# A change to a kernel

A Trainium2 kernel in raw Bass. Each change is traced through the code before it is run; then its result is given, and at the end why.

## The inputs

From the reference program:

~~~python
kernel_name = 'mk_metaformer_d1_conv_nhwc512_r4_04e763'
~~~

The reference program's inputs, by name, type and shape:

~~~text
x: float32 [4, 32, 49, 128]
L0_conv_Wq: float32 [128, 128]
L0_conv_Wk: float32 [128, 128]
L0_conv_Wv: float32 [128, 128]
L0_conv_Wp: float32 [128, 128]
L0_conv_bp: float32 [128]
L0_conv_wq: float32 []
L0_conv_wk: float32 []
L0_conv_wv: float32 []
L0_conv_wa: float32 []
L0_conv_wp: float32 []
L0_ffn_Wg: float32 [128, 8]
L0_ffn_W1: float32 [8, 128, 512]
L0_ffn_b1: float32 [8, 512]
L0_ffn_W2: float32 [8, 512, 128]
L0_ffn_b2: float32 [8, 128]
~~~

## The kernel

This version passes the check below. Parts that the changes do not touch are left out, as marked.

~~~python
from contextlib import ExitStack
import concourse.bass as bass
from concourse import mybir
ALU = mybir.AluOpType
ACT = mybir.ActivationFunctionType
AX = mybir.AxisListType
F32 = mybir.dt.float32
BF16 = mybir.dt.bfloat16
F32R = mybir.dt.float32r
I32 = mybir.dt.int32
F16 = mybir.dt.float16
class Steps:
    def __init__(self, engine, semaphore):
        self.engine, self.semaphore, self.base, self.count = engine, semaphore, 0, 0
    def mark(self, instruction):
        instruction.then_inc(self.semaphore, 1)
        self.count += 1
        return self.count
    def wait(self, mark):
        self.engine.wait_ge(self.semaphore, self.base + mark)
def metaformer_block(nc, x, Wq, Wk, Wv, Wp, bp, lif_w, Wg, W1, b1, W2, b2, out):
    T, B, N, C = x.shape
    TB = T * B
    E, _, HID = W1.shape
    HB = HID // 128
    HEADS = 8
    D = C // HEADS
    NPAD = 64
    PAIRS = TB // 2
    LN1_EPS, LN2_EPS, GATE_EPS = 1e-6, 1e-5, 1e-6
    TOK = TB * N
    TILES = TOK // 128
    R = 7
    G = TILES // R
# ... lines 35 to 41 stand in the diff
    W = R * 128
    GATE_CUTS = [0, 7, 15, 23, 30, 36, 39, 42, 45, TILES]
    GR = max(b - a for a, b in zip(GATE_CUTS, GATE_CUTS[1:]))
# ... lines 45 to 51 stand in the diff
    HALVES = ROWS // 128
    CAP = TOK + ROWS
    PIECES = 2 * TOK // ROWS + E - 1
    PIECES += -PIECES % 4
    PAYLOAD = C + 2
# ... lines 57 to 65 left out
    GATES = len(GATED)
# ... lines 67 to 75 left out
    def norm2_block(g):
        return (128 * GATED[g][1] - 1) // BC
    norm1_slot = {g: max(W * g // BC - 2, 0) if g else -1 for g in range(G)}
    norm2_slot = {g: norm2_block(g) + LAG + 1 for g in range(GATES)}
# ... lines 80 to 83 left out
    def norms(slot):
        return ([(0, g) for g in range(G) if norm1_slot[g] == slot]
                + [(1, g) for g in range(GATES) if norm2_slot[g] == slot])
# ... lines 87 to 95 stand in the diff
                early = turns + early
            else:
                late += turns
        return early, late
# ... lines 100 to 102 left out
    norm_rank = {x: i for i, x in enumerate(norm_order)}
    item_rank, ring = {}, {}
    for s in range(-1, END):
        ring[s] = ring_items(s)
        for it in ring[s][0] + ring[s][1]:
            item_rank[it] = len(item_rank)
    ctx = ExitStack()
    with ctx:
        def sb(name, shape, dt=F32):
            return ctx.enter_context(nc.sbuf_tensor(name, shape, dt))
        def sem(name):
            return ctx.enter_context(nc.semaphore(name))
        PS = ctx.enter_context(nc.psum_tensor("PS", [128, 8, 512], F32))
        RING, KVT_BANK, KV_BANK, Y_BANK, GATE_BANK, OUT_BANK = 0, 2, 3, 5, 6, 7
# ... lines 117 to 128 stand in the diff
        y_turned = [sb(f"y_turned{i}", [128, 1, YROWS], F16) for i in range(2)]
        HY = [sb(f"HY{i}", [128, BC]) for i in range(2)]
        VY = sb("VY", [128, BT, BC])
        ysp = [sb(f"ysp{i}", [128, BC], BF16) for i in range(2)]
        no_rows = sb("no_rows", [BLOCKS, (YROWS - BC) * C], F16)
        osp = sb("osp", [128, TOK], BF16)
        mask = sb("mask", [128, HEADS, D])
        identf = sb("identf", [128, 128])
# ... lines 137 to 143 stand in the diff
        bsg = sb("bsg", [128, 1])
# ... lines 145 to 150 stand in the diff
        Wg_s = sb("Wg_s", [128, E])
        W2_s = sb("W2_s", [128, E, HB, C])
        b1r = sb("b1r", [E * HB, 128])
        b1c = sb("b1c", [128, E * HB])
        b2b = sb("b2b", [128, E, C])
        rank = sb("rank", [128, E])
        score = sb("score", [128, TILES, 2])
        XG = [sb(f"XG{i}", [128, GR, PAYLOAD]) for i in range(SENDING)]
# ... lines 159 to 169 left out
        before = sb("before", [128, 128], BF16)
# ... lines 171 to 182 left out
        region_end = sb("region_end", [128, E], I32)
        rows_in = [sb(f"rows_in{i}", [128, HALVES, PAYLOAD]) for i in range(DEEP)]
        target = [sb(f"target{i}", [128, HALVES], I32) for i in range(DEEP)]
# ... lines 186 to 192 stand in the diff
        passed = spare[:, 0:2 * PIECES * E].rearrange("p (k j e) -> p k j e", k=2, e=E)
        tally = spare[:, 2 * PIECES * E:2 * PIECES * E + E * COUNTS].rearrange("p (e m) -> p e m", e=E)
        W1_s = H_all[:].rearrange("p i w s n -> p (i w s n)")[:, 0:E * HID].rearrange("p (e h) -> p e h", e=E)
        y_rows = nc.dram_tensor("y_rows", (BLOCKS * YROWS, C), F16, kind="Internal").ap()
        shares = ([xT[:, i * 2 * W:(i + 1) * 2 * W] for i in range(3)]
                  + [W1_s.rearrange("p e h -> p (e h)")[:, i * 2 * W:(i + 1) * 2 * W] for i in range(2)]
                  + [W2_s[:].rearrange("p e b c -> p (e b c)")[:, i * 2 * W:(i + 1) * 2 * W] for i in range(2)])
        shares = [a.rearrange("p (n k c) -> p n k c", k=2, c=C) for a in shares]
        by_expert = nc.dram_tensor("by_expert", (E * CAP + ROWS, PAYLOAD), F32, kind="Internal").ap()
        by_token = nc.dram_tensor("by_token", (2 * TOK, C), F32, kind="Internal").ap()
# ... lines 203 to 214 left out
        w_ready = sem("w_ready")
# ... lines 216 to 220 left out
        token_ready = sem("token_ready")
        xn_ready = sem("xn_ready")
        xt_turned = sem("xt_turned")
# ... lines 224 to 229 stand in the diff
        kv_masked = sem("kv_masked")
        y_done = sem("y_done")
        y_copied = sem("y_copied")
# ... lines 233 to 238 left out
        osp_ready = sem("osp_ready")
# ... lines 240 to 273 left out
        def _(sp):
            load_x = lambda g: sp.dma_start(X[:, R * g:R * g + R, :], x_v[:, R * g:R * g + R, :])
            load_x(0).then_inc(x_in[0], 16)
            sp.wait_ge(w_in, 16 * 7)
            for g in range(1, G):
                load_x(g).then_inc(x_in[g], 16)
            sp.dma_start(W2_s[:], W2.rearrange("e (b h) c -> h e b c", h=128)).then_inc(ffn_in, 16)
            sp.dma_start(b1r[:], b1.rearrange("e (b h) -> (e b) h", h=128)).then_inc(ffn_in, 16)
            sp.dma_start(b2b[:], b2.rearrange("e c -> (e c)").partition_broadcast(128)
                         .rearrange("p (e c) -> p e c", c=C)).then_inc(ffn_in, 16)
            sp.wait_ge(no_rows_set, 1)
            with nc.allow_non_contiguous_dma(reason="the rows between two blocks"):
# ... lines 286 to 291 stand in the diff
                with nc.allow_non_contiguous_dma(reason="a channel's tokens of one image"):
                    sp.dma_start(block[0:BC, :].rearrange("r c -> (r c)").rearrange("(b c n) -> c b n", b=SB, n=N),
                                 y_cols[i % 2][:]).then_inc(y_out[i % 2], 16)
                sp.wait_ge(y_out[i % 2], 16 * (i // 2 + 1))
                if i >= 2:
# ... lines 297 to 304 stand in the diff
            for e in range(E // 2):
                end = sp.value_load(region_end[0:1, e:e + 1], min_val=e * CAP, max_val=e * CAP + TOK)
                sp.dma_start(by_expert[bass.ds(end, ROWS), :].rearrange("(p a) c -> p a c", a=HALVES),
                             pad_src).then_inc(padded, 16)
            sp.wait_ge(pieces_ready, 1)
            sp.wait_ge(padded, 16 * (E + 1))
            for i in range(SENDING):
                last = max(g for g in range(GATES) if g % SENDING == i)
                sp.wait_ge(scattered[i], sent_until(last + SENDING))
            for j in range(PIECES):
                start = sp.value_load(piece_start[0:1, j:j + 1], min_val=0, max_val=E * CAP)
                sp.wait_ge(piece_read, j + 1)
                sp.dma_start(rows_in[j % DEEP][:], by_expert[bass.ds(start, ROWS), :]
                             .rearrange("(p a) c -> p a c", a=HALVES)).then_inc(piece_in[j % DEEP], 16)
            for b in range(DEEP):
                sp.wait_ge(rows_sent[b], 16 * HALVES * (PIECES // DEEP))
            sp.wait_ge(down_done, PIECES + AHEAD)
            for g in range(G):
                sp.dma_start(shares[g], by_token_v[:, R * g:R * g + R]).then_inc(shares_in[g], 16)
            for g in range(G):
                sp.wait_ge(out_ready, g + 1)
                sp.dma_start(out_v[:, R * g:R * g + R, :], X[:, R * g:R * g + R, :]).then_inc(stored, 16)
            sp.wait_ge(stored, 16 * G)
        @block.gpsimd
        def _(pool):
            steps = Steps(pool, pools)
            steps.mark(pool.memset(ones[:], 1.0))
            steps.mark(pool.memset(spikes[0][:, :, :, N:NPAD], 0.0))
            steps.mark(pool.memset(spikes[1][:, :, :, N:NPAD], 0.0))
            pool.memset(no_rows[:], 0.0).then_inc(no_rows_set, 1)
            steps.wait(3)
# ... lines 336 to 338 left out
            pool.affine_select(out=identb[:], in_=one, compare_op=ALU.is_equal, fill=0.0, base=0,
# ... lines 340 to 344 left out
            steps.wait(m)
# ... lines 346 to 350 left out
            pool.affine_select(out=before[:], in_=one, compare_op=ALU.is_ge, fill=0.0, base=-1,
                               pattern=[[1, 128]], channel_multiplier=-1).then_inc(consts, 1)
            pool.affine_select(out=upto[:], in_=ones[:, 0:E * E].rearrange("p (e f) -> p e f", f=E),
                               compare_op=ALU.is_ge, fill=0.0, base=0, pattern=[[1, E], [-1, E]],
# ... lines 355 to 360 left out
            m = steps.mark(pool.memset(pad_rows[:], 0.0))
            steps.wait(m)
            pool.memset(pad_rows[:, :, C:C + 1], SKIPPED).then_inc(consts, 1)
# ... lines 364 to 377 left out
            for j in range(PIECES):
# ... lines 379 to 381 left out
                pool.sem_inc(rows_taken, 1)
                for a in range(HALVES):
                    pool.indirect_dma_start(by_token, bass.IndirectOffsetOnAxis(
                        ap=target[b][:, a:a + 1], axis=0), rows_out[b][:, a, :], None,
                        bounds_check=last_row, oob_is_err=False).then_inc(rows_sent[b], 16)
        NCONST = 13
# ... lines 388 to 394 stand in the diff
                act.dma_start(Wg_s[:], Wg).then_inc(w_in, 16)
            act.wait_ge(w_in, 16 * 7)
            nc.scalar.activation(sg[:], lw[:], ACT.Exp, scale=-1.0).then_inc(lw_exp, 1)
            def spread(phase, g):
                act.wait_ge(var_ready, norm_rank[phase, g] + 1)
                cols = slice(*tiles(phase, g))
                nc.scalar.activation(ln[:, phase, 4, cols], ln[:, phase, 3, cols], ACT.Sqrt,
                                     bias=(lneps1, lneps2)[phase][:], scale=1.0 / C).then_inc(std_ready, 1)
            def normalise(phase, g):
# ... lines 404 to 406 left out
                elif g >= SENDING:
# ... lines 408 to 410 left out
                for n in range(k0, k1):
                    dst = XG[g % SENDING][:, n - k0, 0:C] if phase else XN[:, n - k0, :]
                    m = nc.scalar.activation(dst, X[:, n, :], ACT.Identity, scale=ln[:, phase, 5, n:n + 1],
                                             bias=ln[:, phase, 1, n:n + 1])
                m.then_inc(xn_ready, 1)
            def copy_item(item):
                kind, w, b, c = item
                n = item_rank[item]
                act.wait_ge(ring_done, n + 1)
                bank = PS[:, RING + n % 2, :]
                if kind == "turn":
                    k0, k1 = turn_cuts(w, b)[c]
# ... lines 423 to 443 stand in the diff
                    act.wait_ge(consts, NCONST)
                act.wait_ge(kv_done, i + 1)
                if i >= 2:
                    act.wait_ge(y_done, i - 1)
                for head in range(HEADS):
                    cols = slice(head * D, head * D + D)
                    src = PS[:, KV_BANK:KV_BANK + 2, :].rearrange("p h (i c) -> p h i c", i=4)[:, :, :, cols]
                    dst = KV[i % 2][:].rearrange("p i h c -> p h i c")[:, :, :, cols]
                    m = nc.scalar.activation(dst, src, ACT.Copy, scale=mask[:, head, 0:1])
                m.then_inc(kv_masked, 1)
            def copy_y(i):
                act.wait_ge(y_done, i + 1)
                if i >= 2:
                    act.wait_ge(y_out[i % 2], 16 * (i // 2))
                nc.scalar.activation(y_cols[i % 2][:].rearrange("p b n -> p (b n)"), PS[:, Y_BANK, 0:BC],
                                     ACT.Copy, scale=D ** -0.5).then_inc(y_copied, 1)
            def gate_exponents():
                act.wait_ge(gate_in, GATES)
                nc.scalar.activation(below[:], below[:], ACT.Exp).then_inc(gate_exp, 1)
                nc.scalar.activation(below2[:, 1], below2[:, 0], ACT.Exp).then_inc(gate_exp, 1)
            for slot in range(-1, END):
# ... lines 465 to 473 stand in the diff
                    copy_item(it)
                if 1 <= slot <= BLOCKS:
# ... lines 476 to 481 left out
                if 1 <= slot <= BLOCKS:
# ... lines 483 to 498 left out
            def gelu(j, b):
                e = expert_on_act(j)
                act.wait_ge(down_done, j + 1)
                for hb in range(HB):
                    act.wait_ge(up_done, HB * (j + AHEAD) + hb + 1)
                    nc.scalar.activation(hid[b][:, hb, :], PS[:, hb, 0:ROWS], ACT.Gelu,
                                         bias=b1c[:, bass.ds(e * HB + hb, 1)]).then_inc(gelu_done, 1)
            def set_w2(j, b):
                e = expert_on_act(j)
                act.wait_ge(down_done, j + 1)
                nc.scalar.activation(w2_now[b],
                                     W2_s[:].rearrange("p e b c -> p (e b c)")[:, bass.ds(e * HB * C, HB * C)],
                                     ACT.Copy).then_inc(w2_set, 1)
# ... lines 512 to 518 left out
            for g in range(G):
                act.wait_ge(shares_in[g], 16)
                for r in range(R):
                    n = R * g + r
                    m = nc.scalar.activation(shares[g][:, r, 1, :], shares[g][:, r, 1, :], ACT.Copy,
                                             scale=score[:, n, 1:2])
                m.then_inc(second_weighed, 1)
        @block.vector
        def _(v):
            steps = Steps(v, dve)
            do = steps.mark
            do(v.memset(lneps1[:], LN1_EPS))
            do(v.memset(lneps2[:], LN2_EPS))
            def chain(ins):
                steps.wait(do(ins))
            norm_mark = {}
            def norm_stats(phase, g, stage):
# ... lines 536 to 538 left out
                if stage == 0:
                    steps.wait(row_stats_step[0])
# ... lines 541 to 545 left out
                elif stage == 3:
                    steps.wait(norm_mark["gap"])
                    norm_mark["gap"] = do(v.tensor_tensor(l[:, 1, :], l[:, 1, :], l[:, 1, :], ALU.mult))
                elif stage == 4:
                    steps.wait(norm_mark["sum"])
                    norm_mark["mean"] = do(v.tensor_scalar(l[:, 0, :], l[:, 0, :], 0.5, None, ALU.mult))
                elif stage == 5:
                    steps.wait(max(norm_mark["gap"], norm_mark["squares"]))
                    v.scalar_tensor_tensor(l[:, 3, :], l[:, 1, :], C / 4.0, l[:, 2, :], ALU.mult,
                                           ALU.add).then_inc(var_ready, 1)
            row_stats_step = [0]
            def row_stats(rows):
                for k in rows:
                    row_stats_step[0] = do(v.bn_stats(stats[:, k, :], X[:, k, :]))
            def norm_stage(slot, point):
                for phase, g in norms(slot):
                    k0, k1 = tiles(phase, g)
                    if point == RESIDUAL_AT:
                        if phase:
                            add_residual(g)
                        else:
                            v.wait_ge(x_in[g], 16)
                    if STATS_AT <= point < NORM_AT:
                        share = -(-(k1 - k0) // (NORM_AT - STATS_AT))
                        first = k0 + share * (point - STATS_AT)
                        row_stats(range(min(first, k1), min(first + share, k1)))
                    norm_stats(phase, g, point - NORM_AT)
                    norm_spread(phase, g, point - SPREAD_AT)
            def spike_y(i, stage):
                state = VY[:, i % BT, :]
                first, last = i < BT, i >= BLOCKS - BT
                y = y_turned[i % 2][:, 0, 0:BC]
                potential = y if first else HY[i % 2][:]
                if stage == 0:
                    v.wait_ge(y_back[i % 2], 16 * (i // 2 + 1))
                    if not first:
# ... lines 582 to 588 stand in the diff
                    m.then_inc(ysp_ready, 1)
                    if last:
                        v.wait_ge(ysp_ready, i + 1)
                        v.sem_inc(hy_used, 1)
                elif not last:
                    v.scalar_tensor_tensor(state, potential, y_fires[:], potential, ALU.is_lt, ALU.mult
                                           ).then_inc(hy_used, 1)
            y_step = [0]
            def norm_spread(phase, g, stage):
# ... lines 598 to 602 left out
                elif stage == 1:
                    v.wait_ge(rstd_ready, norm_rank[phase, g] + 1)
                    if (phase, g) in ON_SCALAR:
                        v.scalar_tensor_tensor(l[:, 1, :], l[:, 0, :], -1.0, l[:, 5, :], ALU.mult,
                                               ALU.mult).then_inc(shift_ready, 1)
                elif stage == 2 and phase:
                    if g >= SENDING:
                        v.wait_ge(scattered[g % SENDING], sent_until(g))
                    v.tensor_copy(XG[g % SENDING][:, 0:k1 - k0, C], twice_token[:, k0:k1]).then_inc(token_ready, 1)
            def add_residual(g):
# ... lines 613 to 616 left out
                v.tensor_tensor(rows, PS[:, OUT_BANK, :].bitcast(BF16)[:, 0:128 * (k1 - k0)], rows,
                                ALU.add).then_inc(res_added, 1)
                v.wait_ge(res_added, g + 1)
            small = PS[:, GATE_BANK, 0:(GR + 1) * E].rearrange("p (r e) -> p r e", e=E)
            bc = lambda a: a.unsqueeze(2).to_broadcast([128, a.shape[1], E])
            gate_mark = {}
            def choose(g, stage):
# ... lines 624 to 630 left out
                after = lambda *names: steps.wait(max(gate_mark[n] for n in names))
# ... lines 632 to 664 left out
                elif stage == 11:
                    after("hit2")
                    v.tensor_tensor(chosen[:, 0:n, :], hit1, hit2, ALU.add).then_inc(chosen_ready, 1)
                    v.memset(chosen[:, n, :], 0.0).then_inc(chosen_ready, 1)
                elif stage == 12:
                    if g >= SENDING:
                        v.wait_ge(scattered[g % SENDING], sent_until(g))
                    v.tensor_copy(XG[g % SENDING][:, 0:n, C + 1], r1).then_inc(first_ready, 1)
            def rank_rows(g, stage):
# ... lines 674 to 676 left out
                after = lambda *names: steps.wait(max(gate_mark[n] for n in names))
# ... lines 678 to 686 left out
                elif stage == 2:
                    gate_mark["at2"] = do(v.tensor_tensor(t2, t, hit2, ALU.mult))
                elif stage == 3:
# ... lines 690 to 692 left out
                    with nc.allow_low_precision(reason="whole numbers below 2 ** 24"):
                        v.tensor_reduce(place[g % SENDING][:, 0, 0:n], d2, AX.X, ALU.add).then_inc(place_ready, 1)
                elif stage == 4:
                    after("at2")
                    with nc.allow_low_precision(reason="whole numbers below 2 ** 24"):
                        v.tensor_reduce(place[g % SENDING][:, 1, 0:n], t2, AX.X, ALU.add).then_inc(place_ready, 1)
                elif stage == 5:
                    v.tensor_tensor(filled[:], small[:, n, :], filled[:], ALU.add).then_inc(filled_ready, 1)
            def gate_shares():
                v.wait_ge(gate_exp, 2)
                e2, den = below2[:, 1], below2[:, 2]
                chain(v.tensor_reduce(den, below[:], AX.X, ALU.add))
                chain(v.scalar_tensor_tensor(den, den, GATE_EPS, e2, ALU.mult, ALU.add))
                chain(v.tensor_scalar(den, den, 1.0, None, ALU.add))
                chain(v.reciprocal(score[:, :, 0], den))
                chain(v.tensor_tensor(score[:, :, 1], e2, score[:, :, 0], ALU.mult))
                v.sem_inc(shares_ready, 1)
            def gate_stage(slot, point):
                for g in gate_group(slot, 2):
                    rank_rows(g, point)
                for g in gate_group(slot, 1):
                    choose(g, point - CHOOSE_FROM)
            def first_norm():
# ... lines 716 to 719 left out
                v.wait_ge(lw_exp, 1)
                chain(v.tensor_scalar(osg[:], sg[:], 1.0, None, ALU.add))
                do(v.tensor_copy(y_fires[:], osg[:, 3:4]))
# ... lines 723 to 728 stand in the diff
                for k in range(R):
                    m = v.tensor_scalar(XN[:, k, :], X[:, k, :], ln[:, 0, 0, k:k + 1], ln[:, 0, 5, k:k + 1],
                                        ALU.subtract, ALU.mult)
                    if k < R - 1:
# ... lines 733 to 749 stand in the diff
                v.wait_ge(wp_split, 1)
            v.sem_inc(piece_read, DEEP)
            v.sem_inc(rows_ready, AHEAD)
            first_norm()
            prepare_states()
            v.wait_ge(consts, NCONST)
# ... lines 756 to 807 stand in the diff
                        gate_stage(slot, point)
                if slot == 0:
                    split_wp()
            v.wait_ge(filled_ready, GATES)
            chain(v.tensor_copy(region_end[:], filled[:]))
            v.sem_inc(region_ready, 1)
            spread_to = lambda a, n: a.unsqueeze(1).to_broadcast([128, n, E])
            chain(v.tensor_tensor(count1[:, 0], filled[:], region[:], ALU.subtract))
            chain(v.tensor_tensor(tally, counts_at[:].unsqueeze(1).to_broadcast([128, E, COUNTS]),
                                  count1[:, 0].unsqueeze(2).to_broadcast([128, E, COUNTS]), ALU.is_lt))
            chain(v.tensor_reduce(count1[:, 1], tally, AX.X, ALU.add))
            chain(v.tensor_tensor(tally[:, :, 0:E], upto[:], spread_to(count1[:, 1], E), ALU.mult))
            chain(v.tensor_reduce(count1[:, 2], tally[:, :, 0:E], AX.X, ALU.add))
            chain(v.tensor_scalar(count1[:, 3], count1[:, 1], -float(ROWS), float(CAP), ALU.mult, ALU.add))
            chain(v.tensor_tensor(passed[:, 0], piece_no[:].unsqueeze(2).to_broadcast([128, PIECES, E]),
                                  spread_to(count1[:, 2], PIECES), ALU.is_ge))
            chain(v.tensor_reduce(piece_f[:, 0], passed[:, 0], AX.X, ALU.add))
            chain(v.tensor_scalar(piece_f[:, 0], piece_f[:, 0], E - 1.0, None, ALU.min))
            chain(v.tensor_scalar(piece_rank[:], piece_f[:, 0], -1.0, float(E), ALU.mult, ALU.add))
            chain(v.tensor_copy(piece_expert[:], piece_f[:, 0]))
            chain(v.tensor_tensor(passed[:, 1], passed[:, 0], spread_to(count1[:, 3], PIECES), ALU.mult))
            chain(v.tensor_reduce(piece_f[:, 1], passed[:, 1], AX.X, ALU.add))
            chain(v.scalar_tensor_tensor(piece_f[:, 1], piece_no[:], float(ROWS), piece_f[:, 1], ALU.mult, ALU.add))
            chain(v.tensor_scalar(piece_start[:], piece_f[:, 1], float(E * CAP), None, ALU.min))
# ... lines 832 to 834 left out
            v.tensor_copy(b1c[:], PS[:, 1, 0:E * HB]).then_inc(pieces_ready, 1)
            v.wait_ge(pieces_ready, 1)
            def set_up(j, b):
                e = v.value_load(piece_expert[0:1, j:j + 1], min_val=0, max_val=E - 1)
                w1 = W1_s.rearrange("p e h -> p (e h)")[:, bass.ds(e * HID, HID)]
                rows = PS[:, 6 + b % 2, 0:ROWS]
                v.wait_ge(up_done, HB * (j + 1))
# ... lines 842 to 845 left out
                v.tensor_tensor(w1_low[b % 2][:], w1, w1_high[b % 2][:].bitcast(F32), ALU.subtract).then_inc(w1_set, 1)
                v.wait_ge(piece_copied, 2 * j + 1)
                v.tensor_tensor(rows_low[b % 2][:], rows, rows_high[b % 2][:].bitcast(F32),
                                ALU.subtract).then_inc(piece_copied, 1)
            def set_target(j, b, n):
# ... lines 851 to 853 left out
                v.scalar_tensor_tensor(target[b][:], rows_in[b][:, :, C + 1], piece_rank[:, j:j + 1],
                                       rows_in[b][:, :, C], ALU.not_equal, ALU.add).then_inc(piece_read, 1)
            def add_b2(j, b):
                e = v.value_load(piece_expert[0:1, j:j + 1], min_val=0, max_val=E - 1)
                v.wait_ge(down_done, AHEAD + j + 1)
                b2_e = b2b[:].rearrange("p e c -> p (e c)")[:, bass.ds(e * C, C)]
                v.tensor_tensor(rows_out[b], PS[:, 4 + b % 2, 0:ROWS].rearrange("p (a c) -> p a c", a=HALVES),
                                b2_e.unsqueeze(1).to_broadcast([128, HALVES, C]), ALU.add).then_inc(rows_ready, 1)
# ... lines 862 to 874 left out
            for g in range(G):
                v.wait_ge(shares_in[g], 16)
                rows = X[:, R * g:R * g + R, :]
                for r in range(R):
                    n = R * g + r
                    m = do(v.scalar_tensor_tensor(X[:, n, :], shares[g][:, r, 0, :], score[:, n, 0:1], X[:, n, :],
                                                  ALU.mult, ALU.add))
                steps.wait(m)
                v.wait_ge(second_weighed, g + 1)
                v.tensor_tensor(rows, rows, shares[g][:, :, 1, :], ALU.add).then_inc(out_ready, 1)
        @block.tensor
        def _(pe):
            pe.wait_ge(consts, NCONST)
            pe.wait_ge(w_in, 16 * 7)
            for i in range(4):
                m = pe.transpose(PS[:, 0, i * 128:i * 128 + 128], wrow[:, i, :], identf[:])
            m.then_inc(w_turned, 1)
            pe.wait_ge(w_ready, 1)
            def ring_item(item):
                kind, w, b, c = item
                n = item_rank[item]
                bank = PS[:, RING + n % 2, :]
                if n >= 2:
                    pe.wait_ge(ring_copied, n - 1)
                if kind == "turn":
                    first = tiles(w, b)[0]
                    k0, k1 = (k - first for k in turn_cuts(w, b)[c])
                    src = XG[b % SENDING] if w else XN
                    pe.wait_ge(xn_ready, norm_rank[w, b] + 1)
                    for r in range(k0, k1):
                        m = pe.transpose(bank[:, (r - k0) * 128:(r - k0) * 128 + 128], src[:, r, 0:C], identf[:])
                    m.then_inc(ring_done, 1)
# ... lines 907 to 935 stand in the diff
                if i:
                    pe.wait_ge(kv_masked, i)
                for a in range(4):
                    for par in range(2):
                        rows = slice(64 * par, 64 * par + N)
                        m = pe.matmul(PS[:, KV_BANK + par, a * 128:a * 128 + 128], KVT[i % 2][rows, 0, a, :],
                                      KVT[i % 2][rows, 1, a, :], start=True, stop=True)
# ... lines 943 to 956 stand in the diff
                for k in range(k0, k1):
                    m = pe.transpose(PS[:, OUT_BANK, :].bitcast(BF16)[:, (k - k0) * 128:(k - k0) * 128 + 128],
                                     osp[:, k * 128:k * 128 + 128], identb[:])
                m.then_inc(osp_turned, 1)
            small = PS[:, GATE_BANK, 0:(GR + 1) * E].rearrange("p (r e) -> p r e", e=E)
            def logits(g):
                pe.wait_ge(ring_copied, item_rank[last_turn(1, g)] + 1)
# ... lines 964 to 966 left out
                for n in range(k0, k1):
                    m = pe.matmul(small[:, n - k0, :], xT[:, n * 128:n * 128 + 128], Wg_s[:], start=True, stop=True)
# ... lines 969 to 977 left out
            pe.sem_inc(up_done, AHEAD * HB)
            pe.sem_inc(down_done, AHEAD)
            for slot in range(-1, END):
# ... lines 981 to 983 left out
                if 1 <= slot <= BLOCKS:
# ... lines 985 to 988 left out
                if 1 <= slot <= BLOCKS:
# ... lines 990 to 1001 left out
            pe.wait_ge(ring_copied, len(item_rank))
            pe.transpose(PS[:, 1, 0:E * HB], b1r[:], identf[0:E * HB, 0:E * HB]).then_inc(w_turned, 1)
# ... lines 1004 to 1008 left out
            def up(j, b, after_first=True):
                pe.wait_ge(w1_set, 2 * j + 2)
                pe.wait_ge(piece_copied, 2 * j + 2)
                for hb in range(HB):
                    if after_first:
                        pe.wait_ge(gelu_done, HB * (j - 1) + hb + 1)
# ... lines 1015 to 1019 left out
                    pe.matmul(PS[:, hb, 0:ROWS], low, rows, start=False, stop=True).then_inc(up_done, 1)
            def down(j, b):
                pe.wait_ge(w2_set, j + 1)
                pe.wait_ge(rows_ready, j + 1)
                pe.wait_ge(gelu_done, HB * (j + 1))
# ... lines 1025 to 1043 left out
def kernel(**inputs):
# ... lines 1045 to 1052 left out
    for name in _INS:
        a = np.ascontiguousarray(inputs[name])
        arrays[f"in_{name}"] = a
        args.append(nc.dram_tensor(f"in_{name}", a.shape, mb.dt.from_np(a.dtype), kind="ExternalInput").ap())
# ... lines 1057 to 1060 left out
~~~

## The check

Each version is built for the chip and then run in the instruction-level simulator with its race detector on. The run must end, and the outputs must be finite and agree with the reference within bounds. A version can fail by a data race, a semaphore race, a deadlock, NaN or inf, wrong values, a read of memory that it has not written, or a refusal by the build. The simulator fills memory that was never written with NaN and refuses most reads of bytes that still belong to an earlier tile.

## Change 1, to the kernel above

~~~diff
--- before.py
+++ after.py
@@ -35,7 +35,11 @@
     SB = 8
     BLOCKS = TB // SB
     BC = SB * N
-    LAG = 3
+    LAG = 4
+    TAIL = BLOCKS - LAG
+    GROUPS = 4
+    CL = C // GROUPS
+    KP, VP, QP, OP = 0, CL, 2 * CL, 3 * CL
     Y_BEHIND = 2
     SLOTS = BLOCKS + LAG
     assert C == 128 and TB == 128 and HID % 128 == 0 and TOK % (128 * R) == 0 and N <= NPAD and BC <= 512
@@ -45,7 +49,7 @@
     BT = BLOCKS // T
     CHOOSE_FROM = 11
     YROWS = BC + -BC % 16
-    Y_AT = 4
+    Y_AT = 6
     RESIDUAL_AT, STATS_AT, NORM_AT, SPREAD_AT = 1, 2, 6, 13
     ROWS = 256
     SENDING = 5
@@ -87,9 +91,9 @@
     def ring_items(slot):
         early, late = [], []
         if slot + 1 < BLOCKS:
-            early += [("qkv", w, slot + 1, 0) for w in range(3)]
-        if 0 <= slot + 1 - LAG < BLOCKS:
-            late.append(("qkv", 3, slot + 1 - LAG, 0))
+            early += [("qkv", j, slot + 1, 0) for j in range(GROUPS)]
+        if 0 <= slot - Y_BEHIND < BLOCKS:
+            late.append(("out", 0, slot - Y_BEHIND, 0))
         for phase, g in norms(slot):
             turns = [("turn", phase, g, c) for c in range(len(turn_cuts(phase, g)))]
             if slot < 0:
@@ -117,12 +121,13 @@
         X = sb("X", [128, TILES, C])
         XN = sb("XN", [128, R, C])
         xT = sb("xT", [128, TOK])
-        spikes = [sb(f"spikes{i}", [128, 3, SB, NPAD], BF16) for i in range(2)]
-        H_all = sb("H_all", [128, 3, 4, SB, N])
+        spikes = [sb(f"spikes{i}", [128, GROUPS, SB, NPAD], BF16) for i in range(2)]
+        q_spikes = [sb(f"q_spikes{i}", [128, SB, NPAD], BF16) for i in range(2)]
+        H_all = sb("H_all", [128, 3, GROUPS, SB, N])
         H = [H_all[:, i] for i in range(3)]
-        U = sb("U", [128, 4, N])
-        VV = sb("VV", [128, 4, N])
-        OM = sb("OM", [128, 4, N])
+        VV = sb("VV", [128, GROUPS, N])
+        VN = sb("VN", [128, N])
+        o_cols = [sb(f"o_cols{i}", [128, BC]) for i in range(2)]
         KVT = [sb(f"KVT{i}", [128, 2, 4, 128], BF16) for i in range(2)]
         KV = [sb(f"KV{i}", [128, 4, 2, 128], BF16) for i in range(2)]
         y_cols = [sb(f"y_cols{i}", [128, SB, N], F16) for i in range(2)]
@@ -137,7 +142,8 @@
         identb = sb("identb", [128, 128], BF16)
         ones = sb("ones", [128, 128])
         wrow = sb("wrow", [128, 4, C])
-        wT = sb("wT", [128, 4, C])
+        wT = sb("wT", [128, GROUPS, 3, CL])
+        WpT = sb("WpT", [128, C])
         wpT = sb("wpT", [128, 3, C], BF16)
         wres = VY[:].rearrange("p n b -> p (n b)")[:, 0:2 * C].rearrange("p (a b) -> p a b", a=2)
         bp_c = sb("bp_c", [128, 1])
@@ -145,6 +151,8 @@
         lw = sb("lw", [128, 5])
         sg = sb("sg", [128, 5])
         osg = sb("osg", [128, 5])
+        part_sg = sb("part_sg", [128, 1])
+        part_osg = sb("part_osg", [128, 1])
         y_fires = sb("y_fires", [128, 1])
         stats = sb("stats", [128, TILES, 6])
         ln = sb("ln", [128, 2, 6, TILES])
@@ -186,7 +194,7 @@
         lneps1 = sb("lneps1", [128, 1])
         lneps2 = sb("lneps2", [128, 1])
         hid = [sb(f"hid{i}", [128, HB, ROWS]) for i in range(2)]
-        w2_now = [sb(f"w2_now{i}", [128, HB * C])[:] for i in range(2)]
+        w2_now = [a[:].rearrange("p w a c -> p (w a c)").bitcast(F32) for a in KVT]
         rows_out = [osp[:].bitcast(F32)[:, i * ROWS:(i + 1) * ROWS].rearrange("p (a c) -> p a c", a=HALVES)
                     for i in range(DEEP)]
         spare = VY[:].rearrange("p n b -> p (n b)")
@@ -224,6 +232,12 @@
         ring_done = sem("ring_done")
         ring_copied = sem("ring_copied")
         block_done = sem("block_done")
+        q_in = [sem(f"q_in{i}") for i in range(2)]
+        o_copied = sem("o_copied")
+        o_in = [sem(f"o_in{i}") for i in range(2)]
+        osp_in = [sem(f"osp_in{i}") for i in range(2)]
+        v_done = sem("v_done")
+        v_in = sem("v_in")
         kvt_turned = sem("kvt_turned")
         kvt_copied = sem("kvt_copied")
         kv_done = sem("kv_done")
@@ -286,6 +300,24 @@
                 sp.dma_start(y_rows.rearrange("(i r) c -> i (r c)", r=YROWS)[:, BC * C:YROWS * C],
                              no_rows[:]).then_inc(rows_padded, 16)
             sp.wait_ge(rows_padded, 16)
+            by_channel = lambda a: a.rearrange("(j p) n -> p j n", p=CL)
+            def move_q(i):
+                sp.wait_ge(block_done, i + 1)
+                if i >= 2:
+                    sp.wait_ge(y_done, i - 1)
+                sp.dma_start(by_channel(q_spikes[i % 2][:].rearrange("p s n -> p (s n)")),
+                             spikes[i % 2][QP:QP + CL].rearrange("p j s n -> p j (s n)")).then_inc(q_in[i % 2], 16)
+            def move_osp(ob):
+                src = spikes[(ob + LAG) % 2]
+                with nc.allow_non_contiguous_dma(reason="an image's spikes without padding"):
+                    for j in range(GROUPS):
+                        sp.dma_start(osp[CL * j:CL * j + CL, BC * ob:BC * ob + BC].rearrange("p (s n) -> p s n", n=N),
+                                     src[OP:OP + CL, j, :, 0:N]).then_inc(osp_in[ob % 2], 16)
+            def move_out(ob):
+                sp.wait_ge(o_copied, ob + 1)
+                sp.wait_ge(block_done, ob + LAG - 2)
+                sp.dma_start(H[(ob + LAG) % 3][OP:OP + CL].rearrange("p j s n -> p j (s n)"),
+                             by_channel(o_cols[ob % 2][:])).then_inc(o_in[ob % 2], 16)
             def reshape_y(i):
                 block = y_rows[i * YROWS:i * YROWS + YROWS, :]
                 sp.wait_ge(y_copied, i + 1)
@@ -297,8 +329,13 @@
                     sp.wait_ge(hy_used, i - 1)
                 sp.dma_start_transpose(y_turned[i % 2][:], block).then_inc(y_back[i % 2], 16)
             for i in range(BLOCKS):
+                move_q(i)
+                if i >= LAG:
+                    move_osp(i - LAG)
+                if 0 <= i - Y_BEHIND < TAIL:
+                    move_out(i - Y_BEHIND)
                 reshape_y(i)
-            sp.wait_ge(osp_ready, BLOCKS)
+            sp.wait_ge(osp_ready, BLOCKS - TAIL)
             sp.dma_start(W1_s, W1.rearrange("e c h -> c e h")).then_inc(w1_in, 16)
             sp.wait_ge(region_ready, 1)
             pad_src = pad_rows[:]
@@ -388,7 +425,7 @@
         @block.scalar
         def _(act):
             with nc.allow_non_contiguous_dma(reason="a column of biases"):
-                for i, w in enumerate((Wq, Wk, Wv, Wp)):
+                for i, w in enumerate((Wk, Wv, Wq, Wp)):
                     act.dma_start(wrow[:, i, :], w).then_inc(w_in, 16)
                 act.dma_start(lw[:], lif_w.partition_broadcast(128)).then_inc(w_in, 16)
                 act.dma_start(bp_c[:], bp.rearrange("(c a) -> c a", a=1)).then_inc(w_in, 16)
@@ -423,21 +460,30 @@
                     nc.scalar.activation(xT[:, 128 * k0:128 * k1], bank[:, 0:128 * (k1 - k0)],
                                          ACT.Copy).then_inc(ring_copied, 1)
                     return
-                slot = b + (LAG if w == 3 else 0)
-                if slot >= 3:
-                    act.wait_ge(block_done, slot - 2)
-                dst = H[slot % 3][:, w].rearrange("p s n -> p (s n)")
                 src = bank[:, 0:BC]
-                if w == 3:
+                if kind == "out":
+                    if b >= TAIL:
+                        act.wait_ge(block_done, b + LAG - 2)
+                        dst = H[(b + LAG) % 3][:, 0].rearrange("p s n -> p (s n)")
+                    else:
+                        if b >= 2:
+                            act.wait_ge(o_in[b % 2], 16 * (b // 2))
+                        dst = o_cols[b % 2][:]
                     nc.scalar.activation(dst, src, ACT.Identity, scale=sg[:, 4:5],
                                          bias=bsg[:, 0:1]).then_inc(ring_copied, 1)
-                else:
-                    nc.scalar.activation(dst, src, ACT.Copy, scale=sg[:, w:w + 1]).then_inc(ring_copied, 1)
+                    act.wait_ge(ring_copied, n + 1)
+                    act.sem_inc(o_copied, 1)
+                    return
+                if b >= 3:
+                    act.wait_ge(block_done, b - 2)
+                nc.scalar.activation(H[b % 3][0:OP, w].rearrange("p s n -> p (s n)"), src[0:OP], ACT.Copy,
+                                     scale=part_sg[0:OP]).then_inc(ring_copied, 1)
             def copy_kvt(i):
                 act.wait_ge(kvt_turned, i + 1)
                 if i >= 2:
                     act.wait_ge(kv_done, i - 1)
-                nc.scalar.activation(KVT[i % 2][:].rearrange("p w a c -> p (w a c)"), PS[:, KVT_BANK, :].bitcast(BF16),
+                nc.scalar.activation(KVT[i % 2][:].rearrange("p w a (j c) -> p (a j) w c", c=CL),
+                                     PS[:, KVT_BANK, :].bitcast(BF16).rearrange("p (r w c) -> p r w c", w=2, c=CL),
                                      ACT.Copy).then_inc(kvt_copied, 1)
             def mask_kv(i):
                 if i == 0:
@@ -465,9 +511,14 @@
                 if slot < 0:
                     spread(0, 0)
                     act.wait_ge(w_turned, 1)
-                    nc.scalar.activation(wT[:].rearrange("p a c -> p (a c)"), PS[:, 0, :],
+                    nc.scalar.activation(wT[:].rearrange("p j w c -> p w j c"),
+                                         PS[:, 0, 0:3 * C].rearrange("p (w j c) -> p w j c", w=3, c=CL),
                                          ACT.Copy).then_inc(w_ready, 1)
+                    nc.scalar.activation(WpT[:], PS[:, 0, 3 * C:4 * C], ACT.Copy).then_inc(w_ready, 1)
                     act.wait_ge(sg_ready, 1)
+                if slot == BLOCKS:
+                    act.wait_ge(v_done, 1)
+                    act.dma_start(VN[:].rearrange("(j p) n -> p j n", p=CL), VV[OP:OP + CL]).then_inc(v_in, 16)
                 if 1 <= slot <= BLOCKS:
                     copy_kvt(slot - 1)
                 for it in ring[slot][0][:1]:
@@ -582,7 +633,7 @@
                         y_step[0] = do(v.scalar_tensor_tensor(potential, state, osg[:, 3:4], y, ALU.mult, ALU.add))
                 elif stage == 1:
                     if i >= 2:
-                        v.wait_ge(ring_done, item_rank["qkv", 3, i - 2, 0] + 1)
+                        v.wait_ge(ring_done, item_rank["out", 0, i - 2, 0] + 1)
                     if not first:
                         steps.wait(y_step[0])
                     m = v.tensor_scalar(ysp[i % 2][:], potential, y_fires[:], None, ALU.is_ge)
@@ -723,6 +774,10 @@
                 chain(v.reciprocal(sg[:], osg[:]))
                 chain(v.tensor_scalar(osg[:], sg[:], -1.0, 1.0, ALU.mult, ALU.add))
                 v.wait_ge(w_in, 16 * 7)
+                for at, col in ((KP, 1), (VP, 2), (QP, 0), (OP, 4)):
+                    do(v.tensor_copy(part_sg[at:at + CL], sg[at:at + CL, col:col + 1]))
+                    do(v.tensor_copy(part_osg[at:at + CL], osg[at:at + CL, col:col + 1]))
+                v.wait_ge(dve, steps.count)
                 v.tensor_tensor(bsg[:], bp_c[:], sg[:, 4:5], ALU.mult).then_inc(sg_ready, 1)
                 norm_spread(0, 0, 0)
                 norm_spread(0, 0, 1)
@@ -733,17 +788,12 @@
                         do(m)
                 m.then_inc(xn_ready, 1)
             def prepare_states():
-                do(v.memset(OM[:], 1.0))
-                do(v.memset(U[:], 0.0))
-                steps.wait(steps.count)
-                for w, col in enumerate((0, 1, 2, 4)):
-                    do(v.tensor_scalar(OM[:, w, :], OM[:, w, :], osg[:, col:col + 1], None, ALU.mult))
+                do(v.memset(VV[:], 0.0))
                 steps.wait(steps.count)
             def split_wp():
-                v.wait_ge(w_ready, 1)
-                WpT = wT[:, 3, :]
-                chain(v.tensor_copy(wpT[:, 0, :], WpT))
-                chain(v.tensor_tensor(wres[:, 0, :], WpT, wpT[:, 0, :], ALU.subtract))
+                v.wait_ge(w_ready, 2)
+                chain(v.tensor_copy(wpT[:, 0, :], WpT[:]))
+                chain(v.tensor_tensor(wres[:, 0, :], WpT[:], wpT[:, 0, :], ALU.subtract))
                 chain(v.tensor_copy(wpT[:, 1, :], wres[:, 0, :]))
                 chain(v.tensor_tensor(wres[:, 1, :], wres[:, 0, :], wpT[:, 1, :], ALU.subtract))
                 v.tensor_copy(wpT[:, 2, :], wres[:, 1, :]).then_inc(wp_split, 1)
@@ -756,52 +806,50 @@
             chain(v.tensor_copy(filled[:], region[:]))
             for slot in range(END):
                 if slot < SLOTS:
-                    lo = 0 if slot < BLOCKS else 3
-                    hi = 4 if slot >= LAG else 3
-                    h, cur = H[slot % 3], slice(lo, hi)
-                    last = ("qkv", 3, slot - LAG, 0) if slot >= LAG else ("qkv", 2, slot, 0)
-                    v.wait_ge(ring_copied, item_rank[last] + 1)
+                    ob = slot - LAG
+                    h = H[slot % 3]
+                    if slot < BLOCKS:
+                        parts = 128 if ob >= 0 else OP
+                        state, decay = VV[0:parts], part_osg[0:parts]
+                        at = lambda st: h[0:parts, :, st, :]
+                        v.wait_ge(ring_copied, item_rank["qkv", GROUPS - 1, slot, 0] + 1)
+                        if ob >= 0:
+                            v.wait_ge(o_in[ob % 2], 16 * (ob // 2 + 1))
+                    else:
+                        state, decay = VN[:], osg[:, 4:5]
+                        at = lambda st: h[:, 0, st, :]
+                        v.wait_ge(ring_copied, item_rank["out", 0, ob, 0] + 1)
+                        v.wait_ge(v_in, 16)
                     for st in range(SB):
-                        if slot < BLOCKS:
-                            m = do(v.tensor_tensor(h[:, cur, st, :], U[:, cur, :], h[:, cur, st, :], ALU.add))
-                        else:
-                            m = do(v.scalar_tensor_tensor(h[:, 3, st, :], VV[:, 3, :], osg[:, 4:5], h[:, 3, st, :],
-                                                          ALU.mult, ALU.add))
+                        m = do(v.scalar_tensor_tensor(at(st), state, decay, at(st), ALU.mult, ALU.add))
                         y_turn = st == Y_AT and 0 <= slot - Y_BEHIND < BLOCKS
                         norm_stage(slot, 3 * st)
                         gate_stage(slot, 3 * st)
                         if y_turn:
                             spike_y(slot - Y_BEHIND, 0)
                         steps.wait(m)
-                        m = do(v.scalar_tensor_tensor(VV[:, cur, :], h[:, cur, st, :], 1.0,
-                                                      h[:, cur, st, :], ALU.is_lt, ALU.mult))
-                        norm_stage(slot, 3 * st + 1)
-                        gate_stage(slot, 3 * st + 1)
-                        if y_turn:
-                            spike_y(slot - Y_BEHIND, 1)
+                        m = do(v.scalar_tensor_tensor(state, at(st), 1.0, at(st), ALU.is_lt, ALU.mult))
+                        for point in (3 * st + 1, 3 * st + 2):
+                            norm_stage(slot, point)
+                            gate_stage(slot, point)
+                            if y_turn:
+                                spike_y(slot - Y_BEHIND, point - 3 * st)
                         steps.wait(m)
-                        if slot < BLOCKS:
-                            m = do(v.tensor_tensor(U[:, cur, :], VV[:, cur, :], OM[:, cur, :], ALU.mult))
-                        norm_stage(slot, 3 * st + 2)
-                        gate_stage(slot, 3 * st + 2)
-                        if y_turn:
-                            spike_y(slot - Y_BEHIND, 2)
-                        steps.wait(m)
+                    if slot == BLOCKS - 1:
+                        v.sem_inc(v_done, 1)
                     if slot < BLOCKS:
                         if slot >= 2:
-                            v.wait_ge(y_done, slot - 1)
-                        out_s = spikes[slot % 2][:, :, :, 0:N]
-                        m = v.tensor_scalar(out_s, h[:, 0:3, :, :], 1.0, None,
-                                            ALU.is_ge)
-                        m.then_inc(block_done, 1)
-                    if slot >= LAG:
-                        ob = slot - LAG
-                        m = v.tensor_scalar(osp[:, BC * ob:BC * ob + BC],
-                                            h[:, 3].rearrange("p s n -> p (s n)"), 1.0, None, ALU.is_ge)
-                        m.then_inc(osp_ready, 1)
-                        if slot >= BLOCKS:
-                            v.wait_ge(osp_ready, ob + 1)
-                            v.sem_inc(block_done, 1)
+                            v.wait_ge(kvt_turned, slot - 1)
+                            v.wait_ge(q_in[slot % 2], 16 * (slot // 2))
+                        if ob >= 2:
+                            v.wait_ge(osp_in[ob % 2], 16 * GROUPS * (ob // 2))
+                        v.tensor_scalar(spikes[slot % 2][0:parts, :, :, 0:N], h[0:parts], 1.0, None,
+                                        ALU.is_ge).then_inc(block_done, 1)
+                    else:
+                        v.tensor_scalar(osp[:, BC * ob:BC * ob + BC], h[:, 0].rearrange("p s n -> p (s n)"), 1.0, None,
+                                        ALU.is_ge).then_inc(osp_ready, 1)
+                        v.wait_ge(osp_ready, ob - TAIL + 1)
+                        v.sem_inc(block_done, 1)
                 else:
                     for point in range(3 * SB):
                         norm_stage(slot, point)
@@ -907,29 +955,27 @@
                     if item == last_turn(w, b):
                         pe.wait_ge(ring_done, n + 1)
                         pe.sem_inc(xt_turned, 1)
-                elif w < 3:
+                elif kind == "qkv":
                     g = (BC * (b + 1) - 1) // W
                     pe.wait_ge(ring_copied, item_rank[last_turn(0, g)] + 1)
-                    pe.matmul(bank[:, 0:BC], wT[:, w, :], xT[:, BC * b:BC * b + BC], start=True,
-                              stop=True).then_inc(ring_done, 1)
+                    pe.matmul(bank[0:OP, 0:BC], wT[:, w].rearrange("p w c -> p (w c)"), xT[:, BC * b:BC * b + BC],
+                              start=True, stop=True).then_inc(ring_done, 1)
                 else:
                     pe.wait_ge(wp_split, 1)
                     pe.wait_ge(ysp_ready, b + 1)
                     for part in range(3):
                         m = pe.matmul(bank[:, 0:BC], wpT[:, part, :], ysp[b % 2][:], start=(part == 0), stop=(part == 2))
                     m.then_inc(ring_done, 1)
-            def pair(w, p):
-                p *= 2
-                return spikes[p // SB % 2][:, w, p % SB:p % SB + 2, :].rearrange("p h n -> p (h n)")
             def turn_kv(i):
                 pe.wait_ge(block_done, i + 1)
                 if i:
                     pe.wait_ge(kvt_copied, i)
                 bank = PS[:, KVT_BANK, :].bitcast(BF16)
-                for w in range(2):
-                    for a in range(4):
-                        k = (w * 4 + a) * 128
-                        m = pe.transpose(bank[:, k:k + 128], pair(1 + w, 4 * i + a), identb[:])
+                for a in range(4):
+                    for j in range(GROUPS):
+                        k = (a * GROUPS + j) * 2 * CL
+                        pair = spikes[i % 2][0:QP, j, 2 * a:2 * a + 2, :].rearrange("p h n -> p (h n)")
+                        m = pe.transpose(bank[:, k:k + 2 * CL], pair, identb[0:QP, 0:QP])
                 m.then_inc(kvt_turned, 1)
             def key_value(i):
                 pe.wait_ge(kvt_copied, i + 1)
@@ -943,14 +989,19 @@
                 m.then_inc(kv_done, 1)
             def query(i):
                 pe.wait_ge(kv_masked, i + 1)
+                pe.wait_ge(q_in[i % 2], 16 * (i // 2 + 1))
                 if i:
                     pe.wait_ge(y_copied, i)
                 for image in range(SB):
                     m = pe.matmul(PS[:, Y_BANK, N * image:N * image + N], KV[i % 2][:, image // 2, image % 2, :],
-                                  spikes[i % 2][:, 0, image, 0:N], start=True, stop=True)
+                                  q_spikes[i % 2][:, image, 0:N], start=True, stop=True)
                 m.then_inc(y_done, 1)
             def turn_out(g):
-                pe.wait_ge(osp_ready, norm2_block(g) + 1)
+                last = min(norm2_block(g), TAIL - 1)
+                for ob in range(max(last - 1, 0), last + 1):
+                    pe.wait_ge(osp_in[ob % 2], 16 * GROUPS * (ob // 2 + 1))
+                if norm2_block(g) >= TAIL:
+                    pe.wait_ge(osp_ready, norm2_block(g) - TAIL + 1)
                 if g:
                     pe.wait_ge(res_added, g)
                 k0, k1 = GATED[g]
~~~

### Trace

1. Inventory, in diff order.
- Constants: LAG 4, TAIL, GROUPS 4, CL 32, partition bases KP 0, VP 32, QP 64, OP 96; Y_AT 6.
- Ring: four "qkv" items per block, one per group, and an "out" item at slot - 2.
- Buffers: spikes widened, q_spikes, H_all by group, VV, VN, o_cols. U and OM go.
- Weights: wT is [128, 4, 3, 32], WpT separate, part_sg and part_osg new.
- w2_now overlays KVT.
- Semaphores: q_in, o_copied, o_in, osp_in, v_done, v_in.
- SP: move_q, move_osp, move_out; final osp_ready wait 4.
- ACT: weight order K, V, Q, P; copy_item; copy_kvt layout; two PS bank 0 copies, each incrementing w_ready; VN load at slot 16.
- DVE: part scales, prepare_states, split_wp waits w_ready 2, new slot body.
- PE: 96-row matmul, turn_kv, query on q_spikes, turn_out waits.

2. Numbers. TB = 128 and SB = 8 give BLOCKS = 16 and TAIL = 12. TILES = TB*N/128 = N, and seven tiles per group over the seven shares give N = 49, BC = 392. SLOTS = 20. The slot for output block ob is ob + 4.

3. H reuse. move_out(0) waits `block_done` 2 and writes H[1] rows 96:128 for slot 4; slot 1 was the last user, done at block_done 2. For ob = 11, slot 15, it waits 13; slot 12 is the earlier user, done at 13. In the tail b = 12 waits 14, and slot 13 used H[1]. DVE waits `o_in[ob % 2], 16 * (ob // 2 + 1)`: ob = 0 gives 16, ob = 11 gives 96, six transfers per semaphore. The counts agree.

4. o_cols. ACT for b = 2 waits o_in[0] 16, the transfer of ob 0. `o_copied` is raised only after `act.wait_ge(ring_copied, n + 1)`, so the sequencer increment follows completion of the write. That hand-off is ordered.

5. Spikes and q_spikes. DVE for slot 2 waits kvt_turned 1, q_in[0] 16; for slot 6 also osp_in[0] 64, the four DMAs of ob 0. For slot 15, ob = 11, it waits osp_in[1] 320, five rounds. Sharing a semaphore among the four is safe because only the full 64 of a round is awaited and the next round starts after DVE's wait. move_q(2) waits y_done 1, so query(0) has read q_spikes[0]. Padding in all four groups is zeroed by the printed memsets `spikes[0][:, :, :, N:NPAD]`.

6. Could SP stall? Iteration i needs block_done i + 1, then o_copied i - 1, then y_copied i + 1. Middle trip i = 8: "out" 6 is in ring slot 8 and needs spike_y(6) in DVE slot 8, fed by reshape_y(6). DVE slot 10 needs move_out(6), issued in this iteration. y_copied 9 comes from slot 9. Each dependency points backwards, so no cycle shows. Y_AT 6 shifts spike stage 1 from point 13 to 19; norm points 13 and 14 come earlier on DVE, so ACT's normalise is still served. ACT's and PE's unseen slot lines are not guessed at.

7. W1 and KVT overlays. SP waits osp_ready 4, after the last H reads of slots 16 to 19. KVT holds 2*4*128 bf16 = 2048 bytes, equal to 512 fp32, which is HB*C with HB = 4. ACT's mask_kv(15) waits kv_done 16 before set_w2 in ACT's program, so key_value has finished reading.

8. DMA patterns. `by_channel` is "(j p) n -> p j n" on SBUF tensors q_spikes and o_cols, and the VN load does likewise. The later dim j steps 32 whole partitions. The Trainium skill's DMA page says that such an SBUF-side pattern builds and runs but lands inside the partition of dim 0. On the chip q_spikes rows 32:128 would stay unwritten. Whether the simulator follows the flat reading or the chip is not stated. This is a possible fault, first met at move_q(0), after slot 0.

9. The setup of bank 0. PE transposes four weights into `PS[:, 0, i * 128:...]`, increments w_turned, then runs the untouched `pe.wait_ge(w_ready, 1)`. ACT now issues two readers of bank 0:
- the wT copy of `PS[:, 0, 0:3 * C]`, w_ready becomes 1;
- the WpT copy of `PS[:, 0, 3 * C:4 * C]`, w_ready becomes 2.
Before the change one activation read the whole bank, so a count of 1 covered it. Now 1 covers only the first read. Does anything else hold PE back?

10. PE's next writer is ring item 0, in slot -1, a "turn" of phase 0 group 0. Its bank is `PS[:, RING + n % 2, :]` = PS bank 0. The `if n >= 2` test skips ring_copied for n = 0. What remains is `xn_ready` 1. That is raised by DVE in first_norm, after norm_spread(0, 0, ...), which needs std_ready from ACT's `spread(0, 0)`. In ACT's order that spread precedes `act.wait_ge(w_turned, 1)` and both copies. The sg_ready path runs from DVE to ACT, the wrong direction. Apart from those on DVE's own steps, first_norm's printed waits are on lw_exp and w_in, neither after the WpT copy. So xn_ready can be 1 while the WpT read is outstanding.

11. Does DVE's `v.wait_ge(w_ready, 2)` help? It sits in split_wp, run after slot 0's body, and PE reaches item 0 before that. Lines 981 to 983 of PE's loop are left out but unchanged; the passing program raised w_ready only to 1, so they cannot wait for 2. ACT's copy of item 0 waits on PE, not the reverse.

12. Size of the overlap. The WpT copy reads columns 384:512 of all partitions in bank 0; item 0 writes columns from 0 up, reaching 384:512 if its cut holds four tiles. Even with fewer tiles both engines touch the same bank and quadrants, which the PSUM page calls a collision on any address. The accesses have no semaphore edge.

13. Partition starts. DVE and ACT operands start at 0, 32, 64 or 96 with 32, 96 or 128 rows. The turn_kv transpose reads rows 0:64 with a 64 by 64 identity and writes 128 rows. Group order K, V in 64 columns matches copy_kvt's "r w c". These close.

14. Weighing. The unordered pair PE item 0 write against ACT WpT read of PS bank 0 is in setup, before any new DMA, and follows from printed lines with no dependence on simulator addressing. The partition-stepping DMAs rank second. The forecast is that the race detector reports PSUM bank 0 first.

Verdict before the run: it fails with a data race (chance of passing: 8 in 100).

### Result

The version was refused by the build.

~~~text
AssertionError: Cannot rearrange SBTensorHandle or PSumTensorHandle across different partitions
  line 287, in metaformer_block: @block.sync
  line 332, in _: move_q(i)
  line 308, in move_q: sp.dma_start(by_channel(q_spikes[i % 2][:].rearrange("p s n -> p (s n)")),
  line 303, in <lambda>: by_channel = lambda a: a.rearrange("(j p) n -> p j n", p=CL)
~~~

## Trying a fix

Step 8 found it: `move_q(i)`, line 308, rearranges q_spikes across partitions through `by_channel`, line 303. `move_out` and the VN load repeat it. Each needs GROUPS DMAs over plain 32-partition slices, with waits counting all. Steps 9 and 10 found PE's `w_ready` wait short: it needs 2.

~~~diff
--- before.py
+++ after.py
@@ -301,11 +301,11 @@
                              no_rows[:]).then_inc(rows_padded, 16)
             sp.wait_ge(rows_padded, 16)
-            by_channel = lambda a: a.rearrange("(j p) n -> p j n", p=CL)
             def move_q(i):
                 sp.wait_ge(block_done, i + 1)
                 if i >= 2:
                     sp.wait_ge(y_done, i - 1)
-                sp.dma_start(by_channel(q_spikes[i % 2][:].rearrange("p s n -> p (s n)")),
-                             spikes[i % 2][QP:QP + CL].rearrange("p j s n -> p j (s n)")).then_inc(q_in[i % 2], 16)
+                for j in range(GROUPS):
+                    sp.dma_start(q_spikes[i % 2][CL * j:CL * j + CL, :, :],
+                                 spikes[i % 2][QP:QP + CL, j, :, :]).then_inc(q_in[i % 2], 16)
             def move_osp(ob):
                 src = spikes[(ob + LAG) % 2]
@@ -317,6 +317,7 @@
                 sp.wait_ge(o_copied, ob + 1)
                 sp.wait_ge(block_done, ob + LAG - 2)
-                sp.dma_start(H[(ob + LAG) % 3][OP:OP + CL].rearrange("p j s n -> p j (s n)"),
-                             by_channel(o_cols[ob % 2][:])).then_inc(o_in[ob % 2], 16)
+                for j in range(GROUPS):
+                    sp.dma_start(H[(ob + LAG) % 3][OP:OP + CL, j, :, :].rearrange("p s n -> p (s n)"),
+                                 o_cols[ob % 2][CL * j:CL * j + CL, :]).then_inc(o_in[ob % 2], 16)
             def reshape_y(i):
                 block = y_rows[i * YROWS:i * YROWS + YROWS, :]
@@ -468,5 +469,5 @@
                     else:
                         if b >= 2:
-                            act.wait_ge(o_in[b % 2], 16 * (b // 2))
+                            act.wait_ge(o_in[b % 2], 16 * GROUPS * (b // 2))
                         dst = o_cols[b % 2][:]
                     nc.scalar.activation(dst, src, ACT.Identity, scale=sg[:, 4:5],
@@ -519,5 +520,6 @@
                 if slot == BLOCKS:
                     act.wait_ge(v_done, 1)
-                    act.dma_start(VN[:].rearrange("(j p) n -> p j n", p=CL), VV[OP:OP + CL]).then_inc(v_in, 16)
+                    for j in range(GROUPS):
+                        act.dma_start(VN[CL * j:CL * j + CL, :], VV[OP:OP + CL, j, :]).then_inc(v_in, 16)
                 if 1 <= slot <= BLOCKS:
                     copy_kvt(slot - 1)
@@ -815,10 +817,10 @@
                         v.wait_ge(ring_copied, item_rank["qkv", GROUPS - 1, slot, 0] + 1)
                         if ob >= 0:
-                            v.wait_ge(o_in[ob % 2], 16 * (ob // 2 + 1))
+                            v.wait_ge(o_in[ob % 2], 16 * GROUPS * (ob // 2 + 1))
                     else:
                         state, decay = VN[:], osg[:, 4:5]
                         at = lambda st: h[:, 0, st, :]
                         v.wait_ge(ring_copied, item_rank["out", 0, ob, 0] + 1)
-                        v.wait_ge(v_in, 16)
+                        v.wait_ge(v_in, 16 * GROUPS)
                     for st in range(SB):
                         m = do(v.scalar_tensor_tensor(at(st), state, decay, at(st), ALU.mult, ALU.add))
@@ -841,5 +843,5 @@
                         if slot >= 2:
                             v.wait_ge(kvt_turned, slot - 1)
-                            v.wait_ge(q_in[slot % 2], 16 * (slot // 2))
+                            v.wait_ge(q_in[slot % 2], 16 * GROUPS * (slot // 2))
                         if ob >= 2:
                             v.wait_ge(osp_in[ob % 2], 16 * GROUPS * (ob // 2))
@@ -938,5 +940,5 @@
                 m = pe.transpose(PS[:, 0, i * 128:i * 128 + 128], wrow[:, i, :], identf[:])
             m.then_inc(w_turned, 1)
-            pe.wait_ge(w_ready, 1)
+            pe.wait_ge(w_ready, 2)
             def ring_item(item):
                 kind, w, b, c = item
@@ -990,5 +992,5 @@
             def query(i):
                 pe.wait_ge(kv_masked, i + 1)
-                pe.wait_ge(q_in[i % 2], 16 * (i // 2 + 1))
+                pe.wait_ge(q_in[i % 2], 16 * GROUPS * (i // 2 + 1))
                 if i:
                     pe.wait_ge(y_copied, i)
~~~

Every SBUF side now keeps its partitions in dim 0, and each round of q_in, o_in and v_in adds 64, which all five waits count. A later round starts only after the counted increments were awaited. PE holds bank 0 until both ACT reads end. The risks are a fault behind the build stop, such as an ordering in left-out slot lines; a pass is somewhat more likely than not. Chance of passing: 66 in 100.

The patched version passed the check.

The run confirms that the build accepts the 32-partition slices and that the counts of 64 per round close; the patched version was not run on a chip. This cures the fault. It gives up the single DMA per move: `move_q`, `move_out` and the VN load each issue four. PE also starts ring item 0 only after the `WpT` copy. No run tested the `w_ready` hunk alone, so no run shows whether the check would fail without it.

## Why change 1 failed

The deciding rule comes from the build's message: an on-chip handle may not be rearranged across partitions. The Trainium skill's DMA page agrees that dim 0 alone carries them. Before the change the printed SBUF views kept p outermost, and DVE wrote the spikes that `query` and `osp` use on their channel's partition, so no DMA between groups was needed. No program exists for the refused version.

The trace in hindsight. Step 8 reached the right lines and the right dimension, "the later dim j steps 32 whole partitions". It then took the page's "builds and runs" as settling the build and asked only how the simulator would address the bytes. Whether `rearrange` accepts the split on an SBUF handle was left unasked. The `"(j p) n -> p j n"` on `q_spikes` stood out beside the SBUF views printed in the kernel before the change, which all keep p outermost. The same page says to do such blocking "with separate DMAs or on the DRAM side".

Step 14 ranked by time of execution, setup before slot 0, and by independence of the simulator's addressing. A build refusal comes before any execution, so with the build's acceptance of the pattern open, a refusal had to be weighed ahead of the race.

Steps 9 to 12 named a second fault, PE passing at `w_ready` 1 with the `WpT` read still open. The refused version has that gap by its printed lines, with lines 981 to 983 left out, though no run shows a report of it. The patched version closes it with `pe.wait_ge(w_ready, 2)`.

To carry over. When a change moves data between partition groups, check every `rearrange` of an SBUF or PSUM tensor for a partition axis that is split with a part moved behind dim 0. Settle whether the build accepts it before ranking any run-time fault.
